# A change to a kernel

A Trainium2 kernel in Tile for eight cores. Each change is traced through the code before it is run; then its result is given, and at the end why.

## The reference

~~~python
import numpy as np
import jax
import jax.numpy as jnp
def _softmax(x, axis=-1):
    return jax.nn.softmax(x, axis=axis)
def _gelu(x):
    return jax.nn.gelu(x, approximate=True)
def _silu(x):
    return jax.nn.silu(x)
def _sigmoid(x):
    return jax.nn.sigmoid(x)
def _layernorm(x, axis=-1, eps=1e-05):
    m = jnp.mean(x, axis=axis, keepdims=True)
    v = jnp.var(x, axis=axis, keepdims=True)
    return (x - m) / jnp.sqrt(v + eps)
def _scatter_add(tgt, idx, src, axis=0):
    return tgt.at[idx].add(src)
def _segment_sum(src, seg, n):
    return jax.ops.segment_sum(src, seg, n)
kernel_name = 'mk_audio_tower_d1_tok_audfeat1024_r4_bc4ad7'
def setup_float32(seed: int=0):
    np.random.seed(seed)
    _w = jnp.asarray
    def _rec_inputs():
        import jax
        import jax.numpy as jnp
        _rk = jax.random.key(0)
        x = 0.00021031 + 1.00007 * jax.random.normal(jax.random.fold_in(_rk, 1), (16, 750, 256), jnp.float32)
        return x
    x = _rec_inputs()
    def _L0_tok_setup():
        import jax, jax.numpy as jnp
        import numpy as np
        DB4_DEC_LO = np.array([-0.010597401784997278, 0.032883011666982945, 0.030841381835986965, -0.18703481171888114, -0.02798376941698385, 0.6308807679295904, 0.7148465705525415, 0.23037781330885523], dtype=np.float64)
        NUM_LEVELS = 2
        def _afb1d_low(y, h0):
            B, D, N = y.shape
            L = h0.shape[0]
            outsize = (N + L - 1) // 2
            p = 2 * (outsize - 1) - N + L
            yp = jnp.pad(y, ((0, 0), (0, 0), (p // 2, p - p // 2)))
            k = jnp.broadcast_to(h0[None, None, :], (D, 1, L))
            return jax.lax.conv_general_dilated(yp, k, window_strides=(2,), padding='VALID', dimension_numbers=('NCH', 'OIH', 'NCH'), feature_group_count=D)
        key = jax.random.key(0)
        x = jax.random.normal(key, (8, 1024, 256), dtype=jnp.float32)
        h0 = jnp.asarray(DB4_DEC_LO[::-1].copy(), dtype=jnp.float32)
        return {'x': x, 'h0': h0}
    _L0_tok_all = _L0_tok_setup()
    _L0_tok_in = {k: v for k, v in _L0_tok_all.items() if k in ('h0',)}
    del _L0_tok_all
    def _L0_attn_setup():
        import jax, jax.numpy as jnp
        import numpy as np
        NUM_HEADS = 32
        EPS = 1e-15
        key = jax.random.key(0)
        k1, k2, k3, k4 = jax.random.split(key, 4)
        B, N, C = (8, 1024, 256)
        x = jax.random.normal(k1, (B, N, C), dtype=jnp.float32)
        qkv_weight = jax.random.normal(k2, (3 * C, C), dtype=jnp.float32) * C ** (-0.5)
        proj_weight = jax.random.normal(k3, (C, C), dtype=jnp.float32) * C ** (-0.5)
        proj_bias = jax.random.normal(k4, (C,), dtype=jnp.float32) * 0.01
        return {'x': x, 'qkv_weight': qkv_weight, 'proj_weight': proj_weight, 'proj_bias': proj_bias}
    _L0_attn_all = _L0_attn_setup()
    _L0_attn_in = {k: v for k, v in _L0_attn_all.items() if k in ('qkv_weight', 'proj_weight', 'proj_bias')}
    del _L0_attn_all
    def _L0_ffn_setup():
        import jax, jax.numpy as jnp
        import numpy as np
        B, S, H, E = (2, 2048, 256, 8)
        SCALE = 0.5
        key = jax.random.key(0)
        k1, k2 = jax.random.split(key)
        x = jax.random.normal(k1, (B, S, H), dtype=jnp.float32)
        gate_w = jax.random.normal(k2, (E, H), dtype=jnp.float32) * 0.02
        coeff = SCALE * (1.0 + 0.05 * jnp.arange(E, dtype=jnp.float32))
        expert_w = coeff[:, None, None] * jnp.eye(H, dtype=jnp.float32)
        return {'x': x, 'gate_w': gate_w, 'expert_w': expert_w}
    _L0_ffn_all = _L0_ffn_setup()
    _L0_ffn_in = {k: v for k, v in _L0_ffn_all.items() if k in ('gate_w', 'expert_w')}
    del _L0_ffn_all
    return {'x': x, 'L0_tok_h0': _L0_tok_in['h0'], 'L0_attn_qkv_weight': _L0_attn_in['qkv_weight'], 'L0_attn_proj_weight': _L0_attn_in['proj_weight'], 'L0_attn_proj_bias': _L0_attn_in['proj_bias'], 'L0_ffn_gate_w': _L0_ffn_in['gate_w'], 'L0_ffn_expert_w': _L0_ffn_in['expert_w']}
def reference_float32(x, L0_tok_h0, L0_attn_qkv_weight, L0_attn_proj_weight, L0_attn_proj_bias, L0_ffn_gate_w, L0_ffn_expert_w):
    import jax
    import jax.numpy as jnp
    def _L0_tok_ref(x, h0):
        import jax, jax.numpy as jnp
        import numpy as np
        DB4_DEC_LO = np.array([-0.010597401784997278, 0.032883011666982945, 0.030841381835986965, -0.18703481171888114, -0.02798376941698385, 0.6308807679295904, 0.7148465705525415, 0.23037781330885523], dtype=np.float64)
        NUM_LEVELS = 2
        def _afb1d_low(y, h0):
            B, D, N = y.shape
            L = h0.shape[0]
            outsize = (N + L - 1) // 2
            p = 2 * (outsize - 1) - N + L
            yp = jnp.pad(y, ((0, 0), (0, 0), (p // 2, p - p // 2)))
            k = jnp.broadcast_to(h0[None, None, :], (D, 1, L))
            return jax.lax.conv_general_dilated(yp, k, window_strides=(2,), padding='VALID', dimension_numbers=('NCH', 'OIH', 'NCH'), feature_group_count=D)
        y = jnp.swapaxes(x, 1, 2)
        for _ in range(NUM_LEVELS):
            y = _afb1d_low(y, h0)
        return jnp.swapaxes(y, 1, 2)
    def _L0_attn_ref(x, qkv_weight, proj_weight, proj_bias):
        import jax, jax.numpy as jnp
        import numpy as np
        NUM_HEADS = 32
        EPS = 1e-15
        B, N, C = x.shape
        H = NUM_HEADS
        D = C // H
        qkv = jax.nn.relu(jnp.einsum('bnc,oc->bno', x, qkv_weight))
        qkv = qkv.reshape(B, N, 3, H, D)
        q, k, v = (qkv[:, :, 0], qkv[:, :, 1], qkv[:, :, 2])
        v_pad = jnp.concatenate([v, jnp.ones((B, N, H, 1), dtype=v.dtype)], axis=-1)
        vk = jnp.einsum('bnhe,bnhd->bhed', v_pad.astype(jnp.float32), k.astype(jnp.float32))
        vk_q = jnp.einsum('bhed,bnhd->bnhe', vk, q.astype(jnp.float32))
        proj_input = (vk_q[..., :D] / (vk_q[..., D:] + EPS)).astype(qkv.dtype)
        proj_input = proj_input.reshape(B, N, C)
        y = jnp.einsum('bnc,oc->bno', proj_input, proj_weight) + proj_bias
        return y
    def _L0_ffn_ref(x, gate_w, expert_w):
        import jax, jax.numpy as jnp
        import numpy as np
        B, S, H, E = (2, 2048, 256, 8)
        SCALE = 0.5
        scores = jnp.einsum('bsh,eh->bse', x, gate_w)
        chosen = jnp.argmax(scores, axis=-1)
        onehot = jax.nn.one_hot(chosen, gate_w.shape[0], dtype=x.dtype)
        expert_out = jnp.einsum('bsh,efh->bsef', x, expert_w)
        return x + jnp.einsum('bsef,bse->bsf', expert_out, onehot)
    h = _L0_tok_ref(x, L0_tok_h0)
    h = h + _L0_attn_ref(_layernorm(h, axis=-1), L0_attn_qkv_weight, L0_attn_proj_weight, L0_attn_proj_bias)
    h = h + _L0_ffn_ref(_layernorm(h, axis=-1), L0_ffn_gate_w, L0_ffn_expert_w)
    return h
_drawn_inputs = setup_float32
def setup_float32(seed=0):
    import zlib
    import numpy as np
    out = dict(_drawn_inputs(seed))
    spreads = {}
    factors = {'L0_attn_proj_bias': 6.347, 'L0_ffn_gate_w': 2.9}
    for name, (base, spread) in spreads.items():
        noise = np.random.default_rng([zlib.crc32(name.encode()), seed]).standard_normal(out[name].shape)
        drawn = base * np.exp(spread * noise) if base else spread * noise
        out[name] = jnp.asarray(drawn.astype(out[name].dtype))
    for name, factor in factors.items():
        out[name] = (out[name] * factor).astype(out[name].dtype)
    return out
def setup_inputs():
    return {k: jnp.asarray(v).astype(jnp.bfloat16) for k, v in setup_float32(0).items()}
def reference(**inputs):
    out = reference_float32(**{k: v.astype(jnp.float32) for k, v in inputs.items()})
    return jax.tree.map(lambda v: v.astype(jnp.bfloat16), out)
~~~

## The kernel

This version passes the check below.

~~~python
import concourse.bass as bass
from concourse import mybir
from concourse.libnrt import (
    PhysicalAddress,
    get_dma_mask_from_physical,
    logical_to_physical_core_id,
)
BF = mybir.dt.bfloat16
F32 = mybir.dt.float32
U32 = mybir.dt.uint32
ACTF = mybir.ActivationFunctionType
ALU = mybir.AluOpType
GROUPS = [list(range(8))]
EPS_LN = 1e-5
EPS_ATT = 1e-15
NB = 2
TN = 384
ORDER = """
bd1:V bd2:V bd3:V bd4:V bd5:V ws:A wta:P wtb:P wT:A g1:G bd6:V conv0:P io:A hT0:A hsq0:V conv1:P
hT1:A q0:P stA:P qq0:V q1:P hsq1:A msA:A vrA:V gs:V stB:P qq1:A msB:A kv0:P lnA:A vrB:V wes0:V kk0:A
wes1:V kv1:P rrA:A gt:P gT:V weta:P lnB:A kk1:A rrB:A vo0:V vo1:V kv2:P r1A:A wetb:P r1B:A esB:V
ks0:P esA:V kk2:A weT:A vk0:P ks1:P dm0:V dm1:V vo2:A de0:P wpt:P ld0:A vm0:V de1:P vk1:P wpT:V gp:P
vm1:V nu0:P spA:P rd0:A at0:V bi0:P ld1:A gP:V rd1:A nu1:P at1:V spB:P bi1:P scA:P pr0:P mxA:V miA:V
scB:P pr1:P h10:A ohA:V gmA:A h11:A mk0a:P mxB:V miB:V mk0b:P re0:P gmB:A xm0a:V hq0:A xm0b:V rn0:A
mk01:P re1:P g2:G ex0a:P ixB:V ib2:P hq1:A xm01:V ib1:P mq20:V ex0b:P s2:P mq21:V rn1:A ex01:P
xm20:V ex20:P g3:V gl:A xm21:V ex21:P mq10:V gr:A o0:V xm10:V re2:P mq11:V xm11:V ex10:P rn2:A o2:V
ex11:P o1:V
""".split()
def input_shard_spec():
    every = ("core_a", "core_b", "hbm")
    return {
        "x": (every, None, None),
        "L0_attn_qkv_weight": (every, None),
        "L0_ffn_expert_w": (every, None, None),
    }
def windows(ap, n, step, width):
    return bass.AP(ap.tensor, ap.offset, [list(ap.ap[0]), [step, n], [1, width]])
def bc(ap, dim, n):
    shape = list(ap.shape)
    assert shape[dim] == 1, shape
    shape[dim] = n
    return ap.broadcast_to(shape)
def kernel(tc, ins, outs):
    nc = tc.nc
    x = ins["x"]
    out = outs[0]
    V, A, P, T, S = nc.vector, nc.scalar, nc.gpsimd, nc.tensor, nc.sync
    with (
        tc.sbuf_pool(name="const", bufs=1) as cp,
        tc.psum_pool(name="psh", bufs=2) as psh,
        tc.psum_pool(name="psr", bufs=5) as psr,
        tc.psum_pool(name="psw", bufs=1) as psw,
    ):
        def ps(shape, dt=F32):
            return psr.tile(shape, dt, tag="ps", name="ps")
        def sb(name, shape, dt=BF):
            return cp.tile(shape, dt, name=name)
        wall = sb("wall", [128, 2, 768])
        weall = sb("weall", [128, 8, 512])
        oall = sb("oall", [128, 3, 8, 256])
        o = sb("o", [128, 3, 256])
        with (
            tc.collective(replica_groups=GROUPS, shared_outs=[wall[:], weall[:], oall[:]], sems=5) as cc,
        ):
            with tc.manual_schedule(engines={mybir.EngineType.PE, mybir.EngineType.Activation, mybir.EngineType.DVE, mybir.EngineType.SP}):
                body(tc, nc, ins, cc, sb, ps, psh, psw, wall, weall, o)
            dst = out[:, :, :].rearrange("b i f -> (b i) f").rearrange("(r k p) f -> p k r f", k=3, p=128)
            for arm in tc.SwitchCoreId([mybir.EngineType.Pool, mybir.EngineType.SP]):
                rank = arm.logical % 8
                node = arm.node_id_4
                def phys(r):
                    return logical_to_physical_core_id(arm.logical - rank + r, node, trn_type="TRN2")
                sems = cc.sems[2:5]
                if rank:
                    pa = PhysicalAddress.from_phys(phys(0), node_id=node)
                    mask = get_dma_mask_from_physical(phys(rank), phys(0))
                    for k in TILES:
                        cc.remote_dma(oall[:, k, rank, :], o[:, k, :], remote_sem=sems[k], pid=pa.pnc, routing_id=pa.rid, dma_engine_mask=mask)
                else:
                    total = sum(bin(get_dma_mask_from_physical(phys(r), phys(0))).count("1") for r in range(1, 8))
                    for k in TILES:
                        cc.wait_inc(sems[k], total, acquire=[oall[:, k, :, :]])
                        S.dma_start(out=dst[:, k, 0, :], in_=o[:, k, :])
                        S.dma_start(out=dst[:, k, 1:8, :], in_=oall[:, k, 1:8, :])
FILL = dict(s.split(":") for s in """
wtb:3 conv0:13 conv1:2 q0:4 vk0:1 nu1:2 scB:1
""".split())
TILES = sorted(range(3), key=lambda k: [s.startswith(f"o{k}:") for s in ORDER].index(True))
def body(tc, nc, ins, cc, sb, ps, psh, psw, wall, weall, o):
    x = ins["x"]
    V, A, P, T, S = nc.vector, nc.scalar, nc.gpsimd, nc.tensor, nc.sync
    def copy(e, dst, src):
        (A.copy if e == "A" else V.tensor_copy)(dst, src)
    A.preload_act_table_set("natural_log_exp_and_others")
    ones = sb("ones", [128, 192])
    V.memset(ones[:], 1.0)
    w_nat = sb("w_nat", [96, 256])
    S.dma_start(out=w_nat[:], in_=ins["L0_attn_qkv_weight"][:, :])
    h0p = sb("h0p", [128, 16])
    V.memset(h0p[:, 0:4], 0.0)
    V.memset(h0p[:, 12:16], 0.0)
    S.dma_start(out=h0p[:, 4:12], in_=bc(ins["L0_tok_h0"][:].unsqueeze(0), 0, 128))
    xs = [sb(f"x{b}", [128, 5, 256]) for b in range(NB)]
    xl = sb("xl", [110, NB, 256])
    S.dma_start(out=xs[0][:], in_=x[0, 0:640, :].rearrange("(c p) d -> p c d", p=128))
    S.dma_start(out=xl[:], in_=x[:, 640:750, :].rearrange("b p d -> p b d"))
    S.dma_start(out=xs[1][:], in_=x[1, 0:640, :].rearrange("(c p) d -> p c d", p=128))
    we_nat = sb("we_nat", [128, 2, 256])
    wp_nat = sb("wp_nat", [128, 2, 256])
    g_nat = sb("g_nat", [128, 256])
    V.memset(g_nat[:], 0.0)
    bias = sb("bias", [128, 256])
    V.memset(bias[:], 0.0)
    def late_loads():
        V.memset(wp_nat[:, 0, 0:2], 0.0)
        S.dma_start(out=wp_nat[:], in_=ins["L0_attn_proj_weight"][:, :].rearrange("(t p) c -> p t c", p=128))
        S.dma_start(out=we_nat[:], in_=ins["L0_ffn_expert_w"][0, :, :].rearrange("(t p) c -> p t c", p=128))
        S.dma_start(out=g_nat[0:8, :], in_=ins["L0_ffn_gate_w"][:, :])
        S.dma_start(out=bias[0:1, :], in_=ins["L0_attn_proj_bias"][:].unsqueeze(0))
    ident = sb("ident", [128, 128])
    P.affine_select(out=ident[:], in_=ones[:, 0:128], pattern=[[-1, 128]], compare_op=ALU.is_equal, fill=0.0, base=0, channel_multiplier=1)
    ident_eps = sb("ident_eps", [128, 128])
    P.tensor_scalar(ident_eps[:], ident[:], EPS_ATT, None, ALU.mult)
    bm0, bmask = sb("bm0", [128, 128]), sb("bmask", [128, 128])
    P.affine_select(out=bm0[:], in_=ones[:, 0:128], pattern=[[-8, 16], [0, 8]], compare_op=ALU.is_ge, fill=0.0, base=0, channel_multiplier=1)
    P.affine_select(out=bmask[:], in_=bm0[:], pattern=[[8, 16], [0, 8]], compare_op=ALU.is_ge, fill=0.0, base=7, channel_multiplier=-1)
    iota8 = sb("iota8", [128, 1, 8], U32)
    P.iota(iota8[:, 0, :], [[1, 8]], base=0, channel_multiplier=0)
    oc = sb("oc", [128, 1])
    V.memset(oc[:], 1.0 / 256)
    eps = sb("eps", [128, 1], F32)
    V.memset(eps[:], EPS_LN)
    gT = sb("gT", [128, 2, 10])
    V.memset(gT[:, :, 0:1], 1.0 / 256)
    phase = sb("phase", [128, 4])
    with nc.allow_low_precision(reason="a sum of zeros and a one"):
        V.tensor_reduce(phase[:], ident[:].rearrange("p (a r) -> p r a", r=4), mybir.AxisListType.X, ALU.add)
        quarter = sb("quarter", [128, 42])
        V.memset(quarter[:], 0.0)
        V.tensor_reduce(quarter[:, 5:37], ident[:].rearrange("p (a r) -> p a r", r=4), mybir.AxisListType.X, ALU.add)
    warm_ps = psw.tile([128, 512], F32, name="warm_ps")
    def warm(n, cols=512):
        for _ in range(n):
            T.matmul(warm_ps[:, 0:cols], ones[:, 0:128], ones[:, 0:1].broadcast_to([128, cols]), start=True, stop=True)
    warm(3)
    steps = {}
    def step(f):
        steps[f.__name__] = f
        return f
    def each(*tags):
        def deco(f):
            for t in tags:
                steps[f"{f.__name__}{t}"] = lambda e, t=t: f(e, t)
            return f
        return deco
    R = {}
    R["band"] = sb("band", [128, 37])
    @step
    def bd1(e):
        R["hr"] = sb("hr", [128, 5, 4], F32)
        V.tensor_tensor(R["hr"][:], windows(h0p[:, 2:14], 5, 2, 4), bc(phase[:].unsqueeze(1), 1, 5), ALU.mult)
    @step
    def bd2(e):
        R["ev"] = sb("ev", [128, 5], F32)
        V.tensor_reduce(R["ev"][:], R["hr"][:], mybir.AxisListType.X, ALU.add)
    @step
    def bd3(e):
        R["pt"] = sb("pt", [128, 6, 5], F32)
        V.tensor_tensor(R["pt"][:], windows(h0p[:], 6, 2, 5), bc(R["ev"][:, ::-1].unsqueeze(1), 1, 6), ALU.mult)
    @step
    def bd4(e):
        R["taps"] = sb("taps", [128, 6])
        with nc.allow_low_precision(reason="the filter in the inputs' type"):
            V.tensor_reduce(R["taps"][:], R["pt"][:], mybir.AxisListType.X, ALU.add)
    @step
    def bd5(e):
        R["pb"] = sb("pb", [128, 37, 6])
        V.tensor_tensor(R["pb"][:], windows(quarter[:], 37, 1, 6), bc(R["taps"][:].unsqueeze(1), 1, 37), ALU.mult)
    @step
    def bd6(e):
        with nc.allow_low_precision(reason="at most one term is not zero"):
            V.tensor_reduce(R["band"][:], R["pb"][:], mybir.AxisListType.X, ALU.add)
        late_loads()
    def row_sum(e, out, src, acc, bias=0.0):
        with nc.allow_low_precision(reason="means, an operand of the PE"):
            if e == "A":
                A.activation(out, src, ACTF.Copy, scale=-1.0 / 256, bias=bias, accum_out=acc)
            else:
                V.tensor_scalar(out, src, -1.0 / 256, 256 * bias, ALU.mult, ALU.add, accum_out=acc)
    nmw = sb("nmw", [96, 1])
    junk = sb("junk", [128, 4, 256])
    @step
    def ws(e):
        row_sum(e, junk[0:96, 0, :], w_nat[:], nmw[:])
    @step
    def wta(e):
        R["wt"] = ps([128, 2, 96])
        for c in range(2):
            T.matmul(R["wt"][:, c, :], w_nat[:, c * 128:(c + 1) * 128], ident[0:96, 0:96], start=(c == 0), stop=False, skip_group_check=True)
    @step
    def wtb(e):
        for c in range(2):
            T.matmul(R["wt"][:, c, :], bc(nmw[:], 1, 128), ident[0:96, 0:96], start=False, stop=(c == 1), skip_group_check=True)
    @step
    def wT(e):
        R["wT"] = sb("wT", [128, 2, 96])
        copy(e, R["wT"][:], R["wt"][:])
    @step
    def g1(e):
        d = wall[:].rearrange("p c (r j) -> p c r j", r=8)
        inc = cc.remote_dma_broadcast_einops(d, R["wT"][:], remote_sem=cc.sems[0], repeat="R p c j -> S p c R j")
        cc.wait_inc(cc.sems[0], inc, acquire=[wall[:]])
    @step
    def wpt(e):
        R["wpt"] = ps([128, 2, 256], BF)
        for c in range(2):
            for t in range(2):
                T.transpose(R["wpt"][:, c, t * 128:(t + 1) * 128], wp_nat[:, t, c * 128:(c + 1) * 128], ident[:])
    @step
    def wpT(e):
        R["wpT"] = sb("wpT", [128, 2, 256])
        copy(e, R["wpT"][:], R["wpt"][:])
    nme = sb("nme", [128, 2])
    @each(0, 1)
    def wes(e, t):
        row_sum(e, junk[:, 1 + t, :], we_nat[:, t, :], nme[:, t:t + 1], -1.0 / 65536)
    @step
    def weta(e):
        R["wet"] = ps([128, 2, 256])
        for c in range(2):
            for t in range(2):
                p = R["wet"][:, c, t * 128:(t + 1) * 128]
                T.matmul(p, we_nat[:, t, c * 128:(c + 1) * 128], ident[:], start=(c == 0 and t == 0), stop=False, skip_group_check=True)
                if c == t:
                    T.matmul(p, ident[:], ident[:], start=False, stop=False, skip_group_check=True)
    @step
    def wetb(e):
        for c in range(2):
            for t in range(2):
                T.matmul(R["wet"][:, c, t * 128:(t + 1) * 128], bc(nme[:, t:t + 1], 1, 128), ident[:], start=False, stop=(c == 1 and t == 1), skip_group_check=True)
    @step
    def weT(e):
        R["weT"] = sb("weT", [128, 512])
        copy(e, R["weT"][:], R["wet"][:].rearrange("p c f -> p (c f)"))
    @step
    def g2(e):
        inc = cc.remote_dma_broadcast_einops(weall[:], R["weT"][:], remote_sem=cc.sems[1], repeat="R p f -> S p R f")
        cc.wait_inc(cc.sems[1], inc, acquire=[weall[:]])
    gn = sb("gn", [128, 1])
    @step
    def gs(e):
        row_sum(e, junk[:, 3, :], g_nat[:], gn[:])
    @step
    def gt(e):
        R["gt"] = p = ps([128, 2, 9])
        for c in range(2):
            cs = slice(c * 128, (c + 1) * 128)
            T.matmul(p[:, c, 0:8], g_nat[:, cs], ident[:, 0:8], start=(c == 0), stop=False, skip_group_check=True)
            T.matmul(p[:, c, 0:8], bc(gn[:], 1, 128), ident[:, 0:8], start=False, stop=False, skip_group_check=True)
            T.matmul(p[:, c, 8:9], bias[:, cs], ident[:, 0:1], start=False, stop=(c == 1), skip_group_check=True)
    steps["gT"] = lambda e: copy(e, gT[:, :, 1:10], R["gt"][:])
    @step
    def gp(e):
        R["gp"] = p = ps([128, 2, 9])
        for c in range(2):
            for f in range(2):
                T.matmul(p[:, c, :], wp_nat[:, f, c * 128:(c + 1) * 128], gT[:, f, 0:9], start=(c == 0 and f == 0), stop=(c == 1 and f == 1), skip_group_check=True)
    @step
    def gP(e):
        R["gP"] = sb("gP", [128, 2, 9])
        copy(e, R["gP"][:], R["gp"][:])
    h1 = sb("h1", [128, 2, TN])
    h1sq = sb("h1sq", [128, 2, TN])
    def new(name, b, shape, dt=BF):
        R[f"{name}{b}"] = sb(f"{name}_{b}", shape, dt)
        return R[f"{name}{b}"]
    @each(0, 1)
    def conv(e, b):
        R[f"hps{b}"] = hps = psh.tile([128, 2, 192], F32, name="hps")
        for c in range(6):
            src, K = (xs[b][:, c, :], 128) if c < 5 else (xl[:, b, :], 110)
            w = min(37, 192 - 32 * c)
            for g in range(2):
                T.matmul(hps[:, g, 32 * c:32 * c + w], src[:, g * 128:(g + 1) * 128], R["band"][0:K, 0:w], start=(c == 0 and g == 0), stop=False, skip_group_check=True)
    hT_ = sb("hT", [128, 2, TN])
    hsq_ = sb("hsq", [128, 2, TN])
    def cols(b):
        return slice(b * 192, (b + 1) * 192)
    @each(0, 1)
    def hT(e, b):
        copy(e, hT_[:, :, cols(b)], R[f"hps{b}"][:])
    @each(0, 1)
    def hsq(e, b):
        d = hsq_[:, :, cols(b)]
        if e == "A":
            A.activation(d, R[f"hps{b}"][:], ACTF.Square)
        else:
            V.tensor_tensor(d, hT_[:, :, cols(b)], hT_[:, :, cols(b)], ALU.mult)
    SPAN = {"A": (0, 1), "B": (1, 3)}
    rr_, r1_, es_ = sb("rr", [128, 3], F32), sb("r1", [128, 4]), sb("es", [128, 4])
    def tok(k):
        return slice(k * 128, (k + 1) * 128)
    def moments(p, k0, k1, a, a2):
        for k in range(k0, k1):
            for j, src in enumerate((a, a2)):
                for c in range(2):
                    T.matmul(p[:, j, k - k0:k - k0 + 1], src[:, c, tok(k)], oc[:], start=(c == 0), stop=(c == 1))
    @each("A", "B")
    def st(e, s):
        k0, k1 = SPAN[s]
        R[f"st{s}"] = p = ps([128, 2, k1 - k0])
        moments(p, k0, k1, hT_, hsq_)
    @each("A", "B")
    def ms(e, s):
        n = SPAN[s][1] - SPAN[s][0]
        A.activation(new("ms", s, [128, n], F32)[:], R[f"st{s}"][:, 0, :], ACTF.Square)
    @each("A", "B")
    def vr(e, s):
        n = SPAN[s][1] - SPAN[s][0]
        d = new("vr", s, [128, n], F32)
        if n == 1:
            V.tensor_scalar(d[:], R["stA"][:, 1, :], R["msA"][:], R["msA"][:], ALU.max, ALU.subtract)
        else:
            V.scalar_tensor_tensor(d[:], R[f"ms{s}"][:], -1.0, R[f"st{s}"][:, 1, :], ALU.mult, ALU.add)
            V.tensor_scalar(d[:], d[:], 0.0, None, ALU.max)
    @each("A", "B")
    def ln(e, s):
        n = SPAN[s][1] - SPAN[s][0]
        A.activation(new("ln", s, [128, n], F32)[:], R[f"vr{s}"][:], ACTF.Ln, bias=eps[:])
    @each("A", "B")
    def rr(e, s):
        A.activation(rr_[:, slice(*SPAN[s])], R[f"ln{s}"][:], ACTF.Exp, scale=-1.0)
    @each("A", "B")
    def r1(e, s):
        if s == "A":
            A.activation(r1_[:, 0:1], R["lnA"][:], ACTF.Exp, scale=-0.5)
        else:
            A.activation(r1_[0:64, 1:4:2], R["lnB"][0:64, :], ACTF.Exp, scale=-0.5)
            A.activation(r1_[64:128, 2:4], R["lnB"][64:128, :], ACTF.Exp, scale=-0.5)
    @each("A", "B")
    def es(e, s):
        if s == "A":
            V.scalar_tensor_tensor(es_[:, 0:1], R["vrA"][:], EPS_LN, r1_[:, 0:1], ALU.add, ALU.mult)
        else:
            V.scalar_tensor_tensor(es_[:, 1:3], bc(R["vrB"][:, 0:1], 1, 2), EPS_LN, r1_[:, 1:3], ALU.add, ALU.mult)
            V.scalar_tensor_tensor(es_[:, 3:4], R["vrB"][:, 1:2], EPS_LN, r1_[:, 3:4], ALU.add, ALU.mult)
    V.memset(r1_[:], 0.0)
    SEGS = [[(0, slice(0, 128), slice(0, 128)), (1, slice(0, 64), slice(128, 192))], [(1, slice(64, 128), slice(0, 64)), (2, slice(0, 128), slice(64, 192))]]
    kk_, vv_ = sb("kk", [128, 3, 256]), sb("vv", [128, 3, 256])
    @each(0, 1, 2)
    def kv(e, t):
        R[f"kv{t}"] = p = ps([128, 512])
        for c in range(2):
            T.matmul(p[:], hT_[:, c, tok(t)], wall[:, c, 256:768], start=(c == 0), stop=(c == 1))
    def relu(e, d, s):
        if e == "A":
            A.activation(d, s, ACTF.Relu)
        else:
            V.tensor_scalar(d, s, 0.0, None, ALU.max)
    for b in range(NB):
        new("lden", b, [128, 2, 192], F32)
        new("rden", b, [128, 2, 192], F32)
    @each(0, 1, 2)
    def kk(e, t):
        relu(e, kk_[:, t, :], R[f"kv{t}"][:, 0:256])
    @each(0, 1, 2)
    def vo(e, t):
        d, s, r = vv_[:, t, :], R[f"kv{t}"][:, 256:512], rr_[:, t:t + 1]
        if e == "A":
            A.activation(d, s, ACTF.Relu, scale=r)
        else:
            V.tensor_scalar(d, s, r, 0.0, ALU.mult, ALU.max)
    @each(0, 1)
    def q(e, b):
        R[f"q{b}"] = p = ps([128, 2, 192])
        for g in range(2):
            for c in range(2):
                T.matmul(p[:, g, :], wall[:, c, g * 128:(g + 1) * 128], hT_[:, c, cols(b)], start=(c == 0), stop=(c == 1))
    @each(0, 1)
    def qq(e, b):
        relu(e, new("qq", b, [128, 2, 192])[:], R[f"q{b}"][:])
    @each(0, 1)
    def ks(e, b):
        R[f"ks{b}"] = p = ps([128, 2, 1])
        for g in range(2):
            for i, (t, rows, _) in enumerate(SEGS[b]):
                T.matmul(p[:, g, :], kk_[:, t, g * 128:(g + 1) * 128], r1_[:, t + b:t + b + 1], start=(i == 0), stop=(i == 1))
    @each(0, 1)
    def dm(e, b):
        V.tensor_tensor(new("dm", b, [128, 2, 128])[:], bc(bmask[:].unsqueeze(1), 1, 2), bc(R[f"ks{b}"][:], 2, 128), ALU.mult)
    @each(0, 1)
    def vk(e, b):
        R[f"vk{b}"] = p = ps([128, 2, 128])
        first = R.setdefault("vk_first", b) == b
        segs = sorted(SEGS[b], key=lambda s: (s[0] == 1) == first)
        for i, (t, rows, _) in enumerate(segs):
            for g in range(2):
                T.matmul(p[:, g, :], kk_[rows, t, g * 128:(g + 1) * 128], vv_[rows, t, g * 128:(g + 1) * 128], start=(i == 0 and g == 0), stop=(i == 1), skip_group_check=True)
    @each(0, 1)
    def vm(e, b):
        V.tensor_tensor(new("vm", b, [128, 2, 128])[:], R[f"vk{b}"][:], bc(bmask[:].unsqueeze(1), 1, 2), ALU.mult)
    @each(0, 1)
    def de(e, b):
        R[f"de{b}"] = p = ps([128, 2, 192])
        for g in range(2):
            for i, (t, rows, to) in enumerate(SEGS[b]):
                T.matmul(p[:, g, to], bc(es_[:, t + b:t + b + 1], 1, 128), ident_eps[:, rows], start=(g == 0 and i == 0), stop=False, skip_group_check=True)
        for g in range(2):
            T.matmul(p[:, g, :], R[f"dm{b}"][:, g, :], R[f"qq{b}"][:, g, :], start=False, stop=(g == 1), skip_group_check=True)
    @each(0, 1)
    def ld(e, b):
        A.activation(R[f"lden{b}"][:], R[f"de{b}"][:], ACTF.Ln)
    @each(0, 1)
    def rd(e, b):
        A.activation(R[f"rden{b}"][:], R[f"lden{b}"][:], ACTF.Exp, scale=-1.0)
    @each(0, 1)
    def nu(e, b):
        R[f"nu{b}"] = p = ps([128, 2, 192])
        for g in range(2):
            T.matmul(p[:, g, :], R[f"vm{b}"][:, g, :], R[f"qq{b}"][:, g, :], start=True, stop=True)
    at_ = sb("at", [128, 2, TN])
    @each(0, 1)
    def at(e, b):
        V.tensor_tensor(at_[:, :, cols(b)], R[f"nu{b}"][:], R[f"rden{b}"][:], ALU.mult)
    @each(0, 1)
    def bi(e, b):
        for g in range(2):
            T.matmul(R[f"hps{b}"][:, g, :], bias[:, g * 128:(g + 1) * 128], ones[:, 0:192], start=False, stop=False, skip_group_check=True)
    @each(0, 1)
    def pr(e, b):
        for f in range(2):
            for c in range(2):
                T.matmul(R[f"hps{b}"][:, f, :], R["wpT"][:, c, f * 128:(f + 1) * 128], at_[:, c, cols(b)], start=False, stop=(f == 1 and c == 1), skip_group_check=True)
    def h1_out(e, b):
        copy(e, h1[:, :, cols(b)], R[f"hps{b}"][:])
    for b in range(NB):
        steps[f"h1{b}"] = lambda e, b=b: h1_out(e, b)
    @each(0, 1)
    def hq(e, b):
        if e == "A":
            A.activation(h1sq[:, :, cols(b)], R[f"hps{b}"][:], ACTF.Square)
        else:
            (P if e == "Q" else V).tensor_tensor(h1sq[:, :, cols(b)], h1[:, :, cols(b)], h1[:, :, cols(b)], ALU.mult)
    oh = sb("oh", [128, 1, 8])
    r2 = sb("r2", [128, 3], F32)
    @each("A", "B")
    def sp(e, s):
        k0, k1 = SPAN[s]
        R[f"sc{s}"] = p = ps([128, k1 - k0, 9])
        for k in range(k0, k1):
            for c in range(2):
                T.matmul(p[:, k - k0, :], hT_[:, c, tok(k)], gT[:, c, 0:9], start=(k == k0 and c == 0), stop=False, skip_group_check=True)
                T.matmul(p[:, k - k0, :], bc(gT[:, c, 9:10], 1, 128), gT[:, c, 0:9], start=False, stop=False, skip_group_check=True)
    @each("A", "B")
    def sc(e, s):
        k0, k1 = SPAN[s]
        for k in range(k0, k1):
            for c in range(2):
                T.matmul(R[f"sc{s}"][:, k - k0, :], at_[:, c, tok(k)], R["gP"][:, c, :], start=False, stop=(k == k1 - 1 and c == 1), skip_group_check=True)
    @each("A", "B")
    def mx(e, s):
        n = SPAN[s][1] - SPAN[s][0]
        d = new("mx", s, [128, n, 8], F32)
        for k in range(n):
            V.max(d[:, k, :], R[f"sc{s}"][:, k, 1:9])
    @each("A", "B")
    def mi(e, s):
        n = SPAN[s][1] - SPAN[s][0]
        d = new("mi", s, [128, n, 8], U32)
        for k in range(n):
            V.max_index(d[:, k, :], R[f"mx{s}"][:, k, :], R[f"sc{s}"][:, k, 1:9])
    steps["ohA"] = lambda e: V.tensor_tensor(oh[:, 0, :], iota8[:, 0, :], bc(R["miA"][:, 0, 0:1], 1, 8), ALU.is_equal)
    ix = sb("ix", [128, 2])
    steps["ixB"] = lambda e: V.tensor_copy(ix[:], R["miB"][:, :, 0])
    each_e = sb("each_e", [128, 8, 128])
    steps["io"] = lambda e: copy(e, each_e[:], bc(iota8[:, 0, :].unsqueeze(2), 2, 128))
    @step
    def s2(e):
        R["s2"] = ps([128, 3])
        for k in range(3):
            for c in range(2):
                T.matmul(R["s2"][:, k:k + 1], h1sq[:, c, tok(k)], oc[:], start=(c == 0), stop=(c == 1))
    gm_, g3_ = sb("gm", [128, 3], F32), sb("g3", [128, 3], F32)
    @each("A", "B")
    def gm(e, s):
        A.activation(gm_[:, slice(*SPAN[s])], R[f"sc{s}"][:, :, 0], ACTF.Square)
    @step
    def g3(e):
        V.scalar_tensor_tensor(g3_[:], gm_[:], -1.0, R["s2"][:], ALU.mult, ALU.add)
        V.tensor_scalar(g3_[:], g3_[:], 0.0, None, ALU.max)
    @step
    def gl(e):
        R["gl"] = sb("gl", [128, 3], F32)
        A.activation(R["gl"][:], g3_[:], ACTF.Ln, bias=eps[:])
    @step
    def gr(e):
        A.activation(r2[:], R["gl"][:], ACTF.Exp, scale=-0.5)
    for k in range(3):
        new("rn", k, [128, 256])
        new("xm", k, [128, 8, 2, 128])
    @each(0, 1, 2)
    def re(e, k):
        R[f"re{k}"] = p = ps([128, 256])
        for c in range(2):
            T.matmul(p[:, c * 128:(c + 1) * 128], h1[:, c, tok(k)], ident[:], start=True, stop=True)
    @each(0, 1, 2)
    def rn(e, k):
        copy(e, R[f"rn{k}"][:], R[f"re{k}"][:])
    PART = {"0a": (0, 2), "0b": (2, 4), "01": (4, 8), "10": (0, 4), "11": (4, 8), "20": (0, 4), "21": (4, 8)}
    @each("0a", "0b", "01")
    def mk(e, kq):
        e0, e1 = PART[kq]
        R[f"mk{kq}"] = p = ps([128, e1 - e0, 128], BF)
        for j in range(e0, e1):
            T.transpose(p[:, j - e0, :], bc(oh[:, 0, j:j + 1], 1, 128), ident[:])
    @each(1, 2)
    def ib(e, k):
        R[f"ib{k}"] = p = ps([128, 1, 128], BF)
        T.transpose(p[:, 0, :], bc(ix[:, k - 1:k], 1, 128), ident[:])
    @each("10", "11", "20", "21")
    def mq(e, kq):
        h = int(kq[1])
        d = new("mk", kq, [128, 4, 128])
        V.tensor_tensor(d[:], bc(R[f"ib{kq[0]}"][:], 1, 4), each_e[:, 4 * h:4 * h + 4, :], ALU.is_equal)
    @each(*PART)
    def xm(e, kq):
        k, (e0, e1) = int(kq[0]), PART[kq]
        V.tensor_tensor(
            R[f"xm{k}"][:, e0:e1, :, :],
            bc(h1[:, :, tok(k)].unsqueeze(1), 1, e1 - e0),
            bc(R[f"mk{kq}"][:].unsqueeze(2), 2, 2),
            ALU.mult,
        )
    @each(*PART)
    def ex(e, kq):
        k, (e0, e1) = int(kq[0]), PART[kq]
        if e0 == 0:
            R[f"ex{k}"] = ps([128, 256])
        for x8 in range(e0, e1):
            for c in range(2):
                T.matmul(R[f"ex{k}"][:], R[f"xm{k}"][:, x8, c, :], weall[:, x8, c * 256:(c + 1) * 256], start=(x8 == 0 and c == 0), stop=(x8 == 7 and c == 1))
    def o_out(e, k):
        V.scalar_tensor_tensor(o[:, k, :], R[f"ex{k}"][:], r2[:, k:k + 1], R[f"rn{k}"][:], ALU.mult, ALU.add)
    for k in range(3):
        steps[f"o{k}"] = lambda e, k=k: o_out(e, k)
    for s in ORDER:
        name, e = s.split(":")
        if name in FILL:
            warm(int(FILL[name]), 128)
        steps.pop(name)(e)
    assert not steps, sorted(steps)
~~~

## The check

Each version is built for the chip and then run in the instruction-level simulator with its race detector on. The run must end, and the outputs must be finite and agree with the reference within bounds. A version can fail by a data race, a semaphore race, a deadlock, NaN or inf, wrong values, a read of memory that it has not written, or a refusal by the build. The simulator fills memory that was never written with NaN and refuses most reads of bytes that still belong to an earlier tile. Tile gives a tile its slot at its first write; tiles of one tag take their slots in the order in which the code first writes them, while other ready work may be reordered; a deadlock over slots is found when the kernel is built.

## Change 1, to the kernel above

~~~diff
--- before.py
+++ after.py
@@ -16,15 +16,15 @@
 NB = 2
 TN = 384
 ORDER = """
-bd1:V bd2:V bd3:V bd4:V bd5:V ws:A wta:P wtb:P wT:A g1:G bd6:V conv0:P io:A hT0:A hsq0:V conv1:P
-hT1:A q0:P stA:P qq0:V q1:P hsq1:A msA:A vrA:V gs:V stB:P qq1:A msB:A kv0:P lnA:A vrB:V wes0:V kk0:A
-wes1:V kv1:P rrA:A gt:P gT:V weta:P lnB:A kk1:A rrB:A vo0:V vo1:V kv2:P r1A:A wetb:P r1B:A esB:V
-ks0:P esA:V kk2:A weT:A vk0:P ks1:P dm0:V dm1:V vo2:A de0:P wpt:P ld0:A vm0:V de1:P vk1:P wpT:V gp:P
-vm1:V nu0:P spA:P rd0:A at0:V bi0:P ld1:A gP:V rd1:A nu1:P at1:V spB:P bi1:P scA:P pr0:P mxA:V miA:V
-scB:P pr1:P h10:A ohA:V gmA:A h11:A mk0a:P mxB:V miB:V mk0b:P re0:P gmB:A xm0a:V hq0:A xm0b:V rn0:A
-mk01:P re1:P g2:G ex0a:P ixB:V ib2:P hq1:A xm01:V ib1:P mq20:V ex0b:P s2:P mq21:V rn1:A ex01:P
-xm20:V ex20:P g3:V gl:A xm21:V ex21:P mq10:V gr:A o0:V xm10:V re2:P mq11:V xm11:V ex10:P rn2:A o2:V
-ex11:P o1:V
+wta:P bd1:V bd2:V bd3:V bd4:V ws:A wtb:P bd5:V bd6:V wT:A conv0:P conv1:P hT0:A hsq0:V g1:G q0:P
+hT1:A hsq1:V stA:P msA:A q1:P qq0:A stB:P vrA:V lnA:A kv0:P msB:A kv1:P rrA:A qq1:V r1A:A kk0:A
+vrB:V lnB:A kk1:A rrB:A wes0:V kv2:P wes1:V vo0:V r1B:A weta:P wetb:P ks0:P kk2:V vo1:A vo2:A weT:A
+ks1:P esA:V esB:V vk0:P dm0:V de0:P ld0:A dm1:V de1:P gs:V gt:P vk1:P vm0:V nu0:P ld1:A rd0:A gT:V
+rd1:A vm1:V wpt:P wpT:A at0:V gp:P nu1:P spB:P gP:V at1:V io:A spA:P scA:P bi0:P pr0:P h10:A mxA:V
+miA:V gmA:A ohA:V scB:P mxB:V miB:V ixB:V bi1:P pr1:P gmB:A mk0a:P xm0a:V mk0b:P xm0b:V mk01:P ib2:P
+xm01:V mq21:V mq20:V g2:G re0:P h11:A hq1:A ex0a:P hq0:Q s2:P g3:V xm20:V ex0b:P xm21:V rn0:A ex01:P
+re1:P gl:A gr:A o0:V ib1:P mq10:V xm10:V gi:A re2:P mq11:V rn1:A ex20:P ex21:P rn2:A ex10:P xm11:V
+ex11:P o1:A o2:V
 """.split()
 def input_shard_spec():
     every = ("core_a", "core_b", "hbm")
@@ -83,7 +83,7 @@
                         S.dma_start(out=dst[:, k, 0, :], in_=o[:, k, :])
                         S.dma_start(out=dst[:, k, 1:8, :], in_=oall[:, k, 1:8, :])
 FILL = dict(s.split(":") for s in """
-wtb:3 conv0:13 conv1:2 q0:4 vk0:1 nu1:2 scB:1
+wtb:3 conv0:13 conv1:2 q0:4 stB:1 ks1:1 nu1:1 ib2:1 ex0a:1
 """.split())
 TILES = sorted(range(3), key=lambda k: [s.startswith(f"o{k}:") for s in ORDER].index(True))
 def body(tc, nc, ins, cc, sb, ps, psh, psw, wall, weall, o):
@@ -495,16 +495,25 @@
     @step
     def gr(e):
         A.activation(r2[:], R["gl"][:], ACTF.Exp, scale=-0.5)
+    sd = sb("sd", [128, 1], F32)
+    @step
+    def gi(e):
+        A.activation(sd[:], R["gl"][:, 1:2], ACTF.Exp, scale=0.5)
     for k in range(3):
-        new("rn", k, [128, 256])
+        if k != 1:
+            new("rn", k, [128, 256])
         new("xm", k, [128, 8, 2, 128])
     @each(0, 1, 2)
     def re(e, k):
         R[f"re{k}"] = p = ps([128, 256])
         for c in range(2):
-            T.matmul(p[:, c * 128:(c + 1) * 128], h1[:, c, tok(k)], ident[:], start=True, stop=True)
+            T.matmul(p[:, c * 128:(c + 1) * 128], h1[:, c, tok(k)], ident[:], start=(c == 0), stop=(c == 1), skip_group_check=True)
     @each(0, 1, 2)
     def rn(e, k):
+        if k == 1:
+            R["ex1"] = R["re1"]
+            A.activation(R["ex1"][:], R["ex1"][:], ACTF.Copy, scale=sd[:])
+            return
         copy(e, R[f"rn{k}"][:], R[f"re{k}"][:])
     PART = {"0a": (0, 2), "0b": (2, 4), "01": (4, 8), "10": (0, 4), "11": (4, 8), "20": (0, 4), "21": (4, 8)}
     @each("0a", "0b", "01")
@@ -534,12 +543,15 @@
     @each(*PART)
     def ex(e, kq):
         k, (e0, e1) = int(kq[0]), PART[kq]
-        if e0 == 0:
+        if e0 == 0 and k != 1:
             R[f"ex{k}"] = ps([128, 256])
         for x8 in range(e0, e1):
             for c in range(2):
-                T.matmul(R[f"ex{k}"][:], R[f"xm{k}"][:, x8, c, :], weall[:, x8, c * 256:(c + 1) * 256], start=(x8 == 0 and c == 0), stop=(x8 == 7 and c == 1))
+                T.matmul(R[f"ex{k}"][:], R[f"xm{k}"][:, x8, c, :], weall[:, x8, c * 256:(c + 1) * 256], start=(k != 1 and x8 == 0 and c == 0), stop=(x8 == 7 and c == 1), skip_group_check=k == 1)
     def o_out(e, k):
+        if k == 1:
+            A.activation(o[:, 1, :], R["ex1"][:], ACTF.Copy, scale=r2[:, 1:2])
+            return
         V.scalar_tensor_tensor(o[:, k, :], R[f"ex{k}"][:], r2[:, k:k + 1], R[f"rn{k}"][:], ALU.mult, ALU.add)
     for k in range(3):
         steps[f"o{k}"] = lambda e, k=k: o_out(e, k)
~~~

### Trace

1. Hunks in diff order.
 - `ORDER` is rewritten. It moves the first writes of the "ps" tag (psr, 5 banks), swaps engines for some steps (`qq0:A`, `qq1:V`, `vo1:A`, `wpT:A`, `hq0:Q`, `o1:A`), and adds `gi`.
 - `FILL` moves warm matmuls, which touch only `warm_ps`. `TILES`, derived from `ORDER`, changes.
 - `sd` [128,1] F32 and step `gi` are new; `rn_1` is no longer allocated.
 - `re` uses one start per bank. `rn1` scales `re1` in place in PSUM and names it `ex1`.
 - `ex1` gets no tile of its own and no start. `o1` becomes one ScalarE Copy with a scale.

2. Completeness of `ORDER`. The loop ends with `assert not steps`, and `steps.pop(name)` raises on a duplicate or unknown name. Counting families: bd1–bd6; wta, wtb, ws, wT; the A/B steps st, ms, vr, ln, rr, r1, es, sp, sc, mx, mi, gm; kv, kk, vo 0–2; the seven xm and seven ex; mk 0a/0b/01; mq 10/11/20/21; ib1, ib2; re, rn, o 0–2; gl, gr, gi, g1–g3, io, ixB, ohA. Each appears once. The FILL keys wtb, conv0, conv1, q0, stB, ks1, nu1, ib2, ex0a are all step names.

3. Does each `R[...]` and buffer get its value before its reader in the code? 
 - First trips: `wta` needs `w_nat` and `ident`, both issued before the loop. `ws` precedes `wtb`, `bd6` precedes `conv0`, `wT` precedes `g1`, and `g1` precedes `q0`, which reads `wall`.
 - Middle: `lnA` follows `vrA`; `rrA` and `r1A` follow `lnA`. `vo0:V` follows `rrA`, and `vo1:A vo2:A` follow `rrB`. `ks0` follows `r1B`, and `ks1` follows `kk2`. `esA esB` precede `de0`. `vk0` reads tiles 0 and 1 of `vv_`, written by `vo0` and `vo1`. `gs gt` follow `bd6`, whose `late_loads()` loads `g_nat` and `bias`. `gT` precedes `gp`, `spB` and `spA`; `gP` precedes `scA`; `wpT` precedes `pr0`.
 - Late: `ixB` precedes `ib2` and `ib1`; `io` precedes `mq21`. `h11:A` precedes `re1`, `xm20` and `xm10`, whose columns lie past 192. `gmA` and `gmB` precede `g3`. `gr` precedes `o0`, and `gl` precedes `gi`, which precedes `rn1`.
 No reader precedes its writer.

4. Can the five psr slots deadlock? Live "ps" tiles are counted in code order.
 - wt is alone, freed by `wT`. Then q0, stA, q1 make 3; `qq0` frees q0; stB makes 3; `vrA` frees stA; kv0, kv1 make {q1, stB, kv0, kv1}, 4. `qq1` and `vrB` leave {kv0, kv1}; kv2 makes 3; `vo0` leaves 2.
 - wet and ks0 make {kv1, kv2, wet, ks0}, 4. `vo1`, `vo2`, `weT` leave {ks0}. ks1 and vk0 make 3; after `dm0`, de0 makes 3; after `ld0 dm1`, de1, gt and vk1 make {vk0, de1, gt, vk1}, 4. `vm0` frees one and nu0 makes 4 again.
 - `ld1`, `gT`, `vm1` leave {nu0}; wpt makes 2; both go at `wpT`, `at0`. gp, nu1, scB make 3; scB, scA make 2.
 - Tail: mk01 and ib2, 2; re0, ex0, s2, 3; ex0, re1, 2; after `o0`, re1, ib1, re2, 3; after `mq11`, re1, re2, ex2, 3.
 The peak is 4. Each needed release precedes the first write in code order, every other dependency points backward as well, and the manual engines keep that order; no slot cycle remains. The two `hps` tiles fit psh and `warm_ps` fits psw: 5+2+1 = 8 banks.

5. Do the written bits support `ex1` on top of a ScalarE write? `re1` issues c=0 with `start=(c == 0)`: the Trainium skill's page on PSUM says this clears the bits of the whole 2 KiB bank over the written quadrants and overwrites columns 0–127. c=1 without start finds columns 128–255 clear, overwrites and sets them. All 256 columns now have the bit set. With the former start on both, the second would have cleared the first half's bits.

6. Then `A.activation(R["ex1"][:], R["ex1"][:], ACTF.Copy, scale=sd[:])` rewrites the same fp32 words. The same page states that ScalarE writes neither set nor clear the bits and that a following matmul without start accumulates where the bit is set. `ex10` has `start=(k != 1 and ...)` = False on x8=0, a middle trip x8=3, and in `ex11` x8=7. All add to sd·h1. The page's warning that a seed must be 0 concerns bits of uncertain state; here `re1` sets them in that same tile, with nobody else starting in that bank.

7. Is the arithmetic the same? sd = exp(0.5·ln(v+eps)) for tile 1, r2 = exp(-0.5·ln(v+eps)). `o1` gives r2·(sd·h1 + E) = h1 + r2·E, to the precision of Exp, far finer than bf16. The `gl[:, 1:2]` column matches `r2[:, 1:2]`. The seed stays fp32 where it used to round through `rn`.

8. Operand legality. The PSUM output is fp32, a 4-byte type. `sd` is a [128,1] F32 scale, and the ScalarE page allows a per-partition pointer for scale; `vo` uses one with Relu. Copy and Exp need no table beyond the preloaded set: `natural_log_exp_and_others` holds Exp, and cheap functions such as Copy sit in every set. Group checks are bypassed by `skip_group_check=True` on `re` and `k == 1` on `ex`. `scA`'s and `vo1`'s operands keep their earlier shapes.

9. `hq0:Q` runs `P.tensor_tensor` on `h1` and `h1sq`, both SBUF, so the ban on PSUM for GpSimd is not met. It is not an engine in the manual schedule, but `s2` depends on `h1sq` columns 0–191 and `hq0` on `h10`; Tile writes those semaphores. Could it sit behind g2's wait and close a cycle? g2's send needs only `weT`, long before, on every core; `ex0a` ahead of `s2` needs `weall` anyhow. No cycle follows.

10. Bank conflicts around the new accesses: PE `re1`, ACT `rn1`, PE `ex10`/`ex11`, ACT `o1` touch one tile. Tile tracks same-bank pairs of engines and orders them. `ex20`, between `rn1` and `ex10` on PE, is another bank. `vk0`'s 64-row matmul and `vk1`'s use separate banks, with full-height matmuls between.

11. Tail: `TILES` becomes [0, 1, 2]; both sender and receiver index `sems[k]` by k, so reordering leaves each count attached to its tile. The writer of `o[:, 1, :]` is now ScalarE, and the remote send and store still depend on it through the tile. `rn_1` has no remaining reader since `o_out` returns early.

12. Weighing: no fault found. The riskiest new access is `ex10` accumulating onto a ScalarE-written bank; it is closed by `start=(c == 0), stop=(c == 1)` in `re`, which leaves all 256 columns marked. The residual doubt is whether the builder accepts the Copy with a pointer scale in place. The forecast is that the version passes.

Verdict before the run: it passes the check (chance of passing: 86 in 100).

### Result

The version passed the check.

## Why change 1 passed

A near version gave wrong values:

~~~text
AssertionError: relative error 2.320913e-01 > 2e-2
assert 0.23209133036585566 < 0.02
~~~

From that version to this one:

~~~diff
--- before.py
+++ after.py
@@ -508,10 +508,10 @@
         R[f"re{k}"] = p = ps([128, 256])
         for c in range(2):
-            T.matmul(p[:, c * 128:(c + 1) * 128], h1[:, c, tok(k)], ident[:], start=True, stop=True)
+            T.matmul(p[:, c * 128:(c + 1) * 128], h1[:, c, tok(k)], ident[:], start=(c == 0), stop=(c == 1), skip_group_check=True)
     @each(0, 1, 2)
     def rn(e, k):
         if k == 1:
-            R["ex1"] = ps([128, 256])
-            A.activation(R["ex1"][:], R["re1"][:], ACTF.Copy, scale=sd[:])
+            R["ex1"] = R["re1"]
+            A.activation(R["ex1"][:], R["ex1"][:], ACTF.Copy, scale=sd[:])
             return
         copy(e, R[f"rn{k}"][:], R[f"re{k}"][:])
~~~

The likeliest place to break is `ex10`/`ex11`: tile 1 now runs with `start=(k != 1 and x8 == 0 and c == 0)`, so no expert matmul clears the bank, and the first one must add to a seed that ScalarE wrote.

The deciding rule is on the Trainium skill's PSUM page: ScalarE writes neither set nor clear the written bits, and a matmul without start adds where the bit is set and overwrites where it is clear.

`R["ex1"] = R["re1"]` keeps the seed in the tile the PE has just written. `start=(c == 0)` in `re` makes the c=0 matmul clear the bank once and set columns 0–127; c=1 sets 128–255. All 256 bits are therefore set when `ex10` adds.

The near version took `R["ex1"] = ps([128, 256])`, a slot no matmul of that tile had started. Its bits were left by the slot's earlier tenant, and wherever they were clear the first `ex10` matmul overwrote sd·h1. Tile 1 then lost its residual there: finite but wrong, as `0.23209133036585566 < 0.02` reports. Which tenant it was, and which columns were lost, is not printed.

Aliasing with the old `start=True` on both matmuls would leave columns 0–127 clear by the same rule (not run).

The trace in hindsight. Steps 5 and 6 decided it, for the right cause: all 256 bits come from `re1` in the same tile, and the ScalarE write leaves them alone. The near version's wrong values fit that account.

Step 3 is false where it says "`re1`, `xm20` and `xm10`, whose columns lie past 192". `re1` and `xm10` use `tok(1)`, columns 128–255, so they also need `h10` for 128–191; only `xm20` (256–383) lies past 192. `h10:A` does come earlier, so the ordering conclusion stands. Step 7 is false where it says that the residual "used to round through `rn`": `h1` is bf16 and `re1` copies it through an identity, so the bf16 `rn` lost nothing. The equivalence of the two formulas is not affected.

The slot recount again peaks at 4 of 5. Step 2 lists only part of the families; the run confirms the assert held. The pass also settles step 12's doubt about the in-place Copy with a pointer scale at build, though nothing about the chip.

To carry over. When a ScalarE write seeds a PSUM accumulation, check that matmuls in that same tile have set the written bit on every column the later no-start matmuls touch, with a single start per bank.
